# A change to a kernel

A Trainium2 kernel in Tile for eight cores. Each change is traced through the code before it is run; then its result is given, and at the end why.

## The reference

~~~python
import numpy as np
import jax
import jax.numpy as jnp
def _softmax(x, axis=-1):
    return jax.nn.softmax(x, axis=axis)
def _gelu(x):
    return jax.nn.gelu(x, approximate=True)
def _silu(x):
    return jax.nn.silu(x)
def _sigmoid(x):
    return jax.nn.sigmoid(x)
def _layernorm(x, axis=-1, eps=1e-05):
    m = jnp.mean(x, axis=axis, keepdims=True)
    v = jnp.var(x, axis=axis, keepdims=True)
    return (x - m) / jnp.sqrt(v + eps)
def _scatter_add(tgt, idx, src, axis=0):
    return tgt.at[idx].add(src)
def _segment_sum(src, seg, n):
    return jax.ops.segment_sum(src, seg, n)
kernel_name = 'mk_prb_d1_jaxref_r8_150ec5'
def setup_float32(seed: int=0):
    np.random.seed(seed)
    _w = jnp.asarray
    def _L0_attn_setup():
        import jax, jax.numpy as jnp
        import numpy as np
        B, S, D, H = (2, 128, 128, 16)
        DK = D // H
        DE = D // 8
        SCALE = 1.0 / float(np.sqrt(DK))
        def _reference_tuple_inner(X, Wq, Wk, Wv, Wo, We):
            b, s, d = X.shape
            h, dk = (H, d // H)
            ctx = X @ We.T
            influence = jnp.einsum('bqe,bke->bqk', ctx, ctx)
            def heads(W):
                return (X @ W.T).reshape(b, s, h, dk).transpose(0, 2, 1, 3)
            Q, K, V = (heads(Wq), heads(Wk), heads(Wv))
            scores = jnp.einsum('bhqd,bhkd->bhqk', Q, K) * SCALE + 0.1 * influence[:, None]
            attn = jax.nn.softmax(scores, axis=-1)
            out = jnp.einsum('bhqk,bhkd->bhqd', attn, V)
            out = out.transpose(0, 2, 1, 3).reshape(b, s, d) @ Wo.T
            return (out, attn)
        key = jax.random.key(0)
        ks = jax.random.split(key, 6)
        p = lambda k, shape: jax.random.normal(k, shape, dtype=jnp.float32) * 0.02
        return {'X': jax.random.normal(ks[0], (B, S, D), dtype=jnp.float32), 'Wq': p(ks[1], (D, D)), 'Wk': p(ks[2], (D, D)), 'Wv': p(ks[3], (D, D)), 'Wo': p(ks[4], (D, D)), 'We': p(ks[5], (DE, D))}
    _L0_attn_in = _L0_attn_setup()
    def _L0_ffn_setup():
        import jax, jax.numpy as jnp
        import numpy as np
        NUM_EXPERTS = 8
        TOP_K = 2
        key = jax.random.key(0)
        ks = jax.random.split(key, 6)
        B, S, D, F = (2, 256, 128, 512)
        E = NUM_EXPERTS
        sd = 1.0 / np.sqrt(D)
        sf = 1.0 / np.sqrt(F)
        return {'x': jax.random.normal(ks[0], (B, S, D), dtype=jnp.float32), 'gate_w': jax.random.normal(ks[1], (E, D), dtype=jnp.float32) * sd, 'w1': jax.random.uniform(ks[2], (F, E, D), dtype=jnp.float32, minval=-sd, maxval=sd), 'b1': jax.random.uniform(ks[3], (E, F), dtype=jnp.float32, minval=-sd, maxval=sd), 'w2': jax.random.uniform(ks[4], (D, E, F), dtype=jnp.float32, minval=-sf, maxval=sf), 'b2': jax.random.uniform(ks[5], (E, D), dtype=jnp.float32, minval=-sf, maxval=sf)}
    _L0_ffn_in = _L0_ffn_setup()
    _d = {'L0_attn_X': _L0_attn_in['X'], 'L0_attn_Wq': _L0_attn_in['Wq'], 'L0_attn_Wk': _L0_attn_in['Wk'], 'L0_attn_Wv': _L0_attn_in['Wv'], 'L0_attn_Wo': _L0_attn_in['Wo'], 'L0_attn_We': _L0_attn_in['We'], 'L0_ffn_gate_w': _L0_ffn_in['gate_w'], 'L0_ffn_w1': _L0_ffn_in['w1'], 'L0_ffn_b1': _L0_ffn_in['b1'], 'L0_ffn_w2': _L0_ffn_in['w2'], 'L0_ffn_b2': _L0_ffn_in['b2']}
    _x0 = _d['L0_attn_X']
    _d['L0_attn_X'] = jax.random.normal(jax.random.fold_in(jax.random.key(0), 1), (32, 256, 128), dtype=_x0.dtype)
    del _x0
    return _d
def reference_float32(L0_attn_X, L0_attn_Wq, L0_attn_Wk, L0_attn_Wv, L0_attn_Wo, L0_attn_We, L0_ffn_gate_w, L0_ffn_w1, L0_ffn_b1, L0_ffn_w2, L0_ffn_b2):
    def _L0_attn_ref(X, Wq, Wk, Wv, Wo, We):
        import jax, jax.numpy as jnp
        import numpy as np
        B, S, D, H = (2, 128, 128, 16)
        DK = D // H
        DE = D // 8
        SCALE = 1.0 / float(np.sqrt(DK))
        def _reference_tuple_inner(X, Wq, Wk, Wv, Wo, We):
            b, s, d = X.shape
            h, dk = (H, d // H)
            ctx = X @ We.T
            influence = jnp.einsum('bqe,bke->bqk', ctx, ctx)
            def heads(W):
                return (X @ W.T).reshape(b, s, h, dk).transpose(0, 2, 1, 3)
            Q, K, V = (heads(Wq), heads(Wk), heads(Wv))
            scores = jnp.einsum('bhqd,bhkd->bhqk', Q, K) * SCALE + 0.1 * influence[:, None]
            attn = jax.nn.softmax(scores, axis=-1)
            out = jnp.einsum('bhqk,bhkd->bhqd', attn, V)
            out = out.transpose(0, 2, 1, 3).reshape(b, s, d) @ Wo.T
            return (out, attn)
        return _reference_tuple_inner(X, Wq, Wk, Wv, Wo, We)[0]
    def _L0_ffn_ref(x, gate_w, w1, b1, w2, b2):
        import jax, jax.numpy as jnp
        import numpy as np
        NUM_EXPERTS = 8
        TOP_K = 2
        logits = jnp.einsum('bsd,ed->bse', x, gate_w)
        probs = jax.nn.softmax(logits, axis=-1)
        topk_probs, topk_idx = jax.lax.top_k(probs, TOP_K)
        oh = jax.nn.one_hot(topk_idx, NUM_EXPERTS, dtype=x.dtype)
        h = jnp.einsum('bsd,fed,bske->bskf', x, w1, oh)
        h = h + jnp.take(b1, topk_idx, axis=0)
        h = jax.nn.gelu(h)
        y = jnp.einsum('bskf,def,bske->bskd', h, w2, oh)
        y = y + jnp.take(b2, topk_idx, axis=0)
        out = jnp.sum(y * topk_probs[..., None], axis=-2)
        return out
    x = L0_attn_X
    xn = _layernorm(x, axis=-1)
    x = x + _L0_attn_ref(xn, L0_attn_Wq, L0_attn_Wk, L0_attn_Wv, L0_attn_Wo, L0_attn_We) + _L0_ffn_ref(xn, L0_ffn_gate_w, L0_ffn_w1, L0_ffn_b1, L0_ffn_w2, L0_ffn_b2)
    return x
_drawn_inputs = setup_float32
def setup_float32(seed=0):
    import zlib
    import numpy as np
    out = dict(_drawn_inputs(seed))
    spreads = {}
    factors = {'L0_attn_Wq': 8.0,
     'L0_attn_Wk': 8.0,
     'L0_attn_Wv': 8.0,
     'L0_attn_Wo': 8.0,
     'L0_attn_We': 8.0,
     'L0_ffn_b1': 6.983,
     'L0_ffn_b2': 4.924}
    for name, (base, spread) in spreads.items():
        noise = np.random.default_rng([zlib.crc32(name.encode()), seed]).standard_normal(out[name].shape)
        drawn = base * np.exp(spread * noise) if base else spread * noise
        out[name] = jnp.asarray(drawn.astype(out[name].dtype))
    for name, factor in factors.items():
        out[name] = (out[name] * factor).astype(out[name].dtype)
    return out
def setup_inputs():
    return {k: jnp.asarray(v).astype(jnp.bfloat16) for k, v in setup_float32(0).items()}
def reference(**inputs):
    out = reference_float32(**{k: v.astype(jnp.float32) for k, v in inputs.items()})
    return jax.tree.map(lambda v: v.astype(jnp.bfloat16), out)
~~~

## The kernel

This version passes the check below. Parts that the changes do not touch are left out, as marked.

~~~python
import concourse.bass as bass
import concourse.tile as tile
from concourse import mybir
from concourse.libnrt import ArmIdentity
from concourse.kernels.custom_comms.operand import get_peer_info
BF = mybir.dt.bfloat16
F32 = mybir.dt.float32
U32 = mybir.dt.uint32
ALU = mybir.AluOpType
ACT = mybir.ActivationFunctionType
AX = mybir.AxisListType
ENG = mybir.EngineType
NB, S, D, H, DK, DE = 4, 256, 128, 16, 8, 16
NT = NB * S // 128
E, F = 8, 512
SCALE = 1.0 / (DK ** 0.5)
HT = NT // 2
CAP = 192
NSC = CAP * E // 128
# ... lines 20 to 28 stand in the diff
            "L0_ffn_w2": (None, ax, None), "L0_ffn_b1": (ax, None)}
def kernel(tc, ins, outs):
    nc = tc.nc
    out = outs[0]
    X = ins["L0_attn_X"]
    phys = {ArmIdentity(i, n=128).logical: ArmIdentity(i, n=128).pa for i in range(128)}
    with (
        tc.sbuf_pool(name="const", bufs=1) as cp,
        tc.sbuf_pool(name="work", bufs=3) as wp,
        tc.sbuf_pool(name="probs", bufs=6) as pp,
        tc.tile_pool(name="dram", bufs=1, space=bass.MemoryType.DRAM) as dp,
        tc.psum_pool(name="ps_s", bufs=3) as ps_s,
        tc.psum_pool(name="ps_m", bufs=1) as ps_m,
# ... lines 42 to 48 stand in the diff
        def pair_of_banks():
            t = ps_s.tile([128, 2, 512], F32, name="hd", tag="sp")
            return t[:, 0, :], t[:, 1, :]
        with tc.collective(replica_groups=[list(range(8))], shared_outs=[wall[:], every[:]], sems=3) as cc:
          with tc.manual_schedule(engines={ENG.Activation, ENG.PE}):
            x_sb = cp.tile([128, NT, D], BF, name="x_sb")
# ... lines 55 to 61 left out
            b2n = cp.tile([E, D], BF, name="b2n")
# ... lines 63 to 77 left out
            nc.scalar.activation(out=warm[:], in_=epsb[:], func=ACT.Sqrt)
            aq = cp.tile([128, H, 32], BF, name="aq")
# ... lines 80 to 91 stand in the diff
            nc.gpsimd.memset(ident[:], 1.0)
            nc.gpsimd.affine_select(out=ident[:], in_=ident[:], pattern=[[-1, 128]], compare_op=ALU.is_equal,
                                    fill=0.0, base=0, channel_multiplier=1)
# ... lines 95 to 99 left out
            nc.gpsimd.affine_select(out=su[:], in_=ones[:], pattern=[[1, 128]], compare_op=ALU.is_gt,
                                    fill=0.0, base=0, channel_multiplier=-1)
            ce = cp.tile([128, 2, E], F32, name="ce")
            ce4 = ce[:].rearrange("p r (i j) -> p r i j", j=2)
# ... lines 104 to 111 stand in the diff
            hd = [pair_of_banks() for _ in range(3)]
            tw = scratch(BF)
            nc.tensor.transpose(tw[:, 0:128], wnat[:, 1, :], ident[:])
            nc.tensor.transpose(tw[:, 256:280], wegn[:], ident[0:24, 0:24])
            nc.tensor.transpose(tw[:, 128:256], wnat[:, 0, :], ident[:])
            web = tw[:, 256:256 + DE].unsqueeze(1).to_broadcast([128, H, DE])
# ... lines 118 to 124 stand in the diff
                    nc.vector.bn_stats(out=st[:, t, :], in_=x_sb[:, t, :])
            def emit_ag(t0, t1):
                for t in range(t0, t1):
                    nc.vector.bn_aggr(out=mv[:, t, :], in_=st[:, t, :])
                sl = slice(t0, t1)
                nc.scalar.activation(out=rstd[:, sl], in_=mv[:, sl, 1], func=ACT.Sqrt, bias=epsb[:])
            def emit_norm(t0, t1):
# ... lines 132 to 143 stand in the diff
                b, g = divmod(n, 4)
                rhs = xnT[:, 2 * b:2 * b + 2, :].rearrange("p t q -> p (t q)")
                qp = scratch().rearrange("p (i q) -> p i q", i=2)
                kp = qp[:, 0, :] if kbank is None else kbank[:, 0:S]
# ... lines 148 to 157 left out
            def emit_s(n):
                sps = [ps_s.tile([128, 2, 2, S], F32, name="sp") for _ in range(2)]
                for kt in range(2):
                    for j in range(4):
                        nc.tensor.matmul(sps[j // 2][:, j % 2, kt, :], lhsT=qk[32 * j:32 * j + 32, n, 0, kt * 128:kt * 128 + 128],
                                         rhs=qk[32 * j:32 * j + 32, n, 1, :], start=True, stop=True)
                for jp in range(2):
                    pt = pp.tile([128, 2, 2, S], BF, name="pt")
                    pts[2 * n + jp] = (pt, sps[jp])
            def emit_exp(u):
                pt, sp = pts[u]
                nc.scalar.activation(out=pt[:], in_=sp[:], func=ACT.Exp, scale=SCALE)
            rc = cp.tile([128, NB, 2, H], F32, name="rc")
            on = cp.tile([128, NB, 2, H, DK], BF, name="on")
            def emit_av(u):
                n, jp = divmod(u, 2)
                b, g = divmod(n, 4)
                pt, _ = pts.pop(u)
                for jj in range(2):
                    h = 4 * g + jp * 2 + jj
                    for qt in range(2):
                        for kt in range(2):
                            nc.tensor.matmul(av_bank[:, qt, h, :], lhsT=pt[:, jj, kt, qt * 128:qt * 128 + 128],
                                             rhs=vaug[:, 2 * b + kt, h, :], start=(kt == 0), stop=(kt == 1))
                if u % 8 == 7:
                    emit_on(b)
            def emit_on(b):
# ... lines 185 to 203 stand in the diff
                    nc.tensor.matmul(vp[:, i, :, :], lhsT=xnT[:, 4 * hf + i, :], rhs=wvT[:], start=True, stop=True)
                nc.vector.tensor_copy(out=vaug[:, 4 * hf:4 * hf + 4, :, 0:DK], in_=vp)
            head = tc.manual_schedule(engines={ENG.DVE})
# ... lines 207 to 223 left out
            emit_s(0)
            emit_norm(2, 8)
            ev = emit_qk(1, act=True)
            emit_xt(2, 4, hd[2][0])()
            emit_xt(4, 8, hd[2][1])()
# ... lines 229 to 235 stand in the diff
            lg = cp.tile([128, NT, E], F32, name="lg")
            nc.vector.tensor_copy(out=lg[:], in_=lg_ps)
            w1d = cp.tile([128, 4, D], BF, name="w1d")
            nc.gpsimd.tensor_tensor(out=w1d[:], in0=w1n[:], in1=w1n[:, :, D - 1:D].to_broadcast([128, 4, D]), op=ALU.subtract)
            def emit_expert_weights():
# ... lines 241 to 247 left out
                cc.remote_dma_broadcast_einops(wall[:], mine[:], remote_sem=cc.sems[0], repeat="R p f -> S p R f")
                cc.wait_inc(cc.sems[0], 16, acquire=[wall[:]])
# ... lines 250 to 272 left out
            nc.vector.tensor_tensor(out=oh[:].rearrange("p k t e -> p (k t) e"),
                                    in0=iota8[:].unsqueeze(1).to_broadcast([128, 2 * NT, E]),
                                    in1=mif[:].rearrange("p k t -> p (k t)").unsqueeze(2).to_broadcast([128, 2 * NT, E]), op=ALU.is_equal)
            ms = cp.tile([128, 2, HT, E], BF, name="ms")
            nc.vector.tensor_tensor(out=ms[:].rearrange("p h t e -> p (h t) e"), in0=oh[:, 0, :, :], in1=oh[:, 1, :, :], op=ALU.add)
            emit_v(0)
# ... lines 279 to 285 stand in the diff
                bc = [128, NT, E]
                nc.vector.scalar_tensor_tensor(out=q[:], in0=r[:], scalar=float(NSC), in1=ce[:, 0:1, :].to_broadcast(bc), op0=ALU.mult, op1=ALU.add)
                nc.vector.scalar_tensor_tensor(out=q1[:], in0=r[:], scalar=128.0, in1=ce[:, 1:2, :].to_broadcast(bc), op0=ALU.is_ge, op1=ALU.mult)
                nc.vector.tensor_scalar(out=q2[:], in0=r[:], scalar1=float(CAP), scalar2=float(FAR), op0=ALU.is_ge, op1=ALU.mult)
                nc.vector.tensor_tensor(out=q[:], in0=q[:], in1=q1[:], op=ALU.add)
                nc.vector.tensor_tensor(out=q[:], in0=q[:], in1=q2[:], op=ALU.add)
                for k in range(2):
# ... lines 293 to 304 stand in the diff
                nc.sync.dma_start(out=xt[:].rearrange("p s d -> p (s d)"), in_=dst[:, :].rearrange("(p s) d -> p (s d)", p=128))
            def emit_route():
                pf = av_flat[:, 0:NT * E].rearrange("p (h t e) -> p h t e", h=2, e=E)
                nc.tensor.matmul(pf, lhsT=su[:], rhs=ms[:], start=True, stop=False)
                for tt in range(HT - 1):
                    n = HT - 1 - tt
                    nc.tensor.matmul(pf[:, :, tt + 1:HT, :], lhsT=ones[:], rhs=ms[:, :, tt:tt + 1, :].to_broadcast([128, 2, n, E]),
                                     start=False, stop=(tt == HT - 2))
# ... lines 313 to 326 stand in the diff
                                        in1=sm[:].unsqueeze(1).to_broadcast([128, 2, NT]), op=ALU.mult)
# ... lines 328 to 334 stand in the diff
                    nc.tensor.transpose(gt[0:E, t * 128:t * 128 + 128], gateb[:, t, :], ident[:])
# ... lines 336 to 362 stand in the diff
                                         start=(c == 0), stop=(c == 3))
                for c in range(4):
                    for j in range(2):
# ... lines 366 to 406 stand in the diff
                nc.vector.scalar_tensor_tensor(out=ok[:, 0:na], in0=rcf, scalar=1.0 / DEN[0], in1=ok[:, 0:na], op0=ALU.is_le, op1=ALU.mult)
                nc.vector.tensor_scalar(out=ok[:, na:NOK], in0=idx[:].rearrange("p k t -> p (k t)"), scalar1=float(FAR), scalar2=None, op0=ALU.is_lt)
                nc.vector.tensor_reduce(out=cnt[:], in_=ok[:], axis=AX.X, op=ALU.add)
                nc.vector.tensor_copy(out=cntb[:], in_=cnt[:])
# ... lines 411 to 497 stand in the diff
                if n and n % 4 == 0:
                    held.append(2 * n)
                else:
# ... lines 501 to 541 stand in the diff
~~~

## The check

Each version is built for the chip and then run in the instruction-level simulator with its race detector on. The run must end, and the outputs must be finite and agree with the reference within bounds. A version can fail by a data race, a semaphore race, a deadlock, NaN or inf, wrong values, a read of memory that it has not written, or a refusal by the build. The simulator fills memory that was never written with NaN and refuses most reads of bytes that still belong to an earlier tile. Tile gives a tile its slot at its first write; tiles of one tag take their slots in the order in which the code first writes them, while other ready work may be reordered; a deadlock over slots is found when the kernel is built.

## Change 1, to the kernel above

~~~diff
--- before.py
+++ after.py
@@ -20,9 +20,9 @@
 EW = 2 * F
 FAR = 1 << 20
 PASSES = 3
+ROW = D + 2 + 2 * E
 DEN = (1e-25, 1e30)
 NG = 16
-PRE = 10
 def input_shard_spec():
     ax = ("core_a", "core_b", "hbm")
     return {"L0_attn_X": (ax, None, None), "L0_ffn_w1": (None, ax, None),
@@ -42,7 +42,8 @@
     ):
         wall = cp.tile([128, E, EW], BF, name="wall")
         every = cp.tile([128, 8, NB, 2 * D], BF, name="every")
-        av_bank = ps_m.tile([128, 2, H, DK + 1], F32, name="av_bank")
+        av_full = ps_m.tile([128, 512], F32, name="av_full")
+        av_bank = av_full[:, 0:2 * H * (DK + 1)].rearrange("p (q h r) -> p q h r", q=2, h=H)
         misc = ps_m.tile([128, 512], F32, name="misc")
         def scratch(dt=F32):
             return misc[:] if dt == F32 else misc[:].bitcast(BF)
@@ -80,12 +81,11 @@
             ak = cp.tile([128, H, 32], BF, name="ak")
             nc.vector.memset(aq[:], 0.0)
             nc.vector.memset(ak[:], 0.0)
-            zt = cp.tile([128, NSC * D], BF, name="zt")
+            zt = cp.tile([128, NSC * ROW // 2], F32, name="zt")
             nc.vector.memset(zt[:], 0.0)
-            G = cp.tile([128, 2, NT, D], BF, name="G")
-            nc.vector.memset(G[:], 0.0)
-            Xs = [dp.tile([128 * NSC, D], BF, name=f"Xs{h}") for h in range(2)]
-            Ys = [dp.tile([128 * NSC, D], BF, name=f"Ys{h}") for h in range(2)]
+            Xs = [dp.tile([128 * NSC, ROW // 2], F32, name=f"Xs{h}") for h in range(2)]
+            xn = cp.tile([128, NT, ROW], BF, name="xn")
+            xnf = xn[:].bitcast(F32)
             for h in range(2):
                 nc.sync.dma_start(out=Xs[h][:, :].rearrange("(p s) d -> p (s d)", p=128), in_=zt[:])
             ident = cp.tile([128, 128], BF, name="ident")
@@ -104,8 +104,18 @@
             nc.gpsimd.iota(ce4[:, 0, :, :], pattern=[[3, E // 2], [1, 2]], base=0, channel_multiplier=0, allow_small_or_imprecise_dtypes=True)
             nc.gpsimd.iota(ce4[:, 1, :, :], pattern=[[0, E // 2], [64 * NSC - 1, 2]], base=2 - 128 * NSC, channel_multiplier=0,
                            allow_small_or_imprecise_dtypes=True)
+            nc.gpsimd.iota(xnf[:, :, D // 2:D // 2 + 1].rearrange("p (h t) o -> p h (t o)", h=2), pattern=[[0, 2], [128, HT]], base=-256,
+                           channel_multiplier=1, allow_small_or_imprecise_dtypes=True)
+            tokc = cp.tile([128, HT * 128], BF, name="tokc")
+            nc.gpsimd.iota(tokc[:], pattern=[[1, HT * 128]], base=-256, channel_multiplier=0, allow_small_or_imprecise_dtypes=True)
+            off = cp.tile([128, 2 * (PASSES - 1), NT], F32, name="off")
+            nc.gpsimd.memset(off[:], -4096.0)
+            for h in range(2):
+                for p in range(PASSES - 1):
+                    nc.gpsimd.memset(off[:, h * (PASSES - 1) + p, h * HT:h * HT + HT], float(-CAP * (p + 1)))
             vaug = cp.tile([128, NT, H, DK + 1], BF, name="vaug")
             nc.gpsimd.memset(vaug[:, :, :, DK:DK + 1], 1.0)
+            vflat = vaug[:].rearrange("p t h r -> p (t h r)")
             gT = cp.tile([128, E], BF, name="gT")
             wvT = cp.tile([128, D], BF, name="wvT")
             woT = cp.tile([128, D], BF, name="woT")
@@ -118,7 +128,6 @@
             st = cp.tile([128, NT, 6], F32, name="st")
             mv = cp.tile([128, NT, 2], F32, name="mv")
             rstd = cp.tile([128, NT], F32, name="rstd")
-            xn = cp.tile([128, NT, D], BF, name="xn")
             xnT = cp.tile([128, NT, 128], BF, name="xnT")
             def emit_st(t0, t1):
                 for t in range(t0, t1):
@@ -132,12 +141,12 @@
                 sl = slice(t0, t1)
                 nc.vector.reciprocal(out=rstd[:, sl], in_=rstd[:, sl])
                 for t in range(t0, t1):
-                    nc.vector.tensor_scalar(out=xn[:, t, :], in0=x_sb[:, t, :], scalar1=mv[:, t, 0:1],
+                    nc.vector.tensor_scalar(out=xn[:, t, 0:D], in0=x_sb[:, t, :], scalar1=mv[:, t, 0:1],
                                             scalar2=rstd[:, t:t + 1], op0=ALU.subtract, op1=ALU.mult)
             def emit_xt(t0, t1, bank):
                 tp = bank.bitcast(BF)
                 for t in range(t0, t1):
-                    nc.tensor.transpose(tp[:, (t - t0) * 128:(t - t0) * 128 + 128], xn[:, t, :], ident[:])
+                    nc.tensor.transpose(tp[:, (t - t0) * 128:(t - t0) * 128 + 128], xn[:, t, 0:D], ident[:])
                 return lambda: nc.vector.tensor_copy(out=xnT[:, t0:t1, :].rearrange("p t q -> p (t q)"), in_=tp[:, 0:128 * (t1 - t0)])
             qk = cp.tile([128, NG, 2, S], BF, name="qk")
             def emit_qk(n, kbank=None, act=False):
@@ -185,19 +194,17 @@
                 nc.vector.reciprocal(out=rc[:, b, :, :], in_=av_bank[:, :, :, DK])
                 nc.vector.tensor_tensor(out=on[:, b, :, :, :], in0=av_bank[:, :, :, 0:DK],
                                         in1=rc[:, b, :, :].unsqueeze(3).to_broadcast([128, 2, H, DK]), op=ALU.mult)
-            acc = cp.tile([128, NT, D], F32, name="acc")
             ot = cp.tile([128, NB, 2 * 128], BF, name="ot")
             def emit_fin1(b):
                 ps = scratch(BF)
                 for qt in range(2):
                     nc.tensor.transpose(ps[:, qt * 128:qt * 128 + 128], on[:, b, qt, :, :].rearrange("p h r -> p (h r)"), ident[:])
                 nc.vector.tensor_copy(out=ot[:, b, :], in_=ps[:, 0:256])
-            def emit_fin2(b):
-                fin = scratch()[:, 0:256].rearrange("p (t d) -> p t d", d=D)
-                for qt in range(2):
-                    nc.tensor.matmul(fin[:, qt, :], lhsT=ot[:, b, qt * 128:qt * 128 + 128], rhs=woT[:], start=True, stop=False)
-                    nc.tensor.matmul(fin[:, qt, :], lhsT=gateT[:, 2 * b + qt, :], rhs=b2n[:], start=False, stop=True)
-                nc.vector.tensor_tensor(out=acc[:, 2 * b:2 * b + 2, :], in0=fin, in1=x_sb[:, 2 * b:2 * b + 2, :], op=ALU.add)
+            fins = [av_full[:].rearrange("p (t d) -> p t d", d=D), misc[:].rearrange("p (t d) -> p t d", d=D)]
+            def emit_wo(h):
+                for t in range(HT):
+                    nc.tensor.matmul(fins[h][:, t, :], lhsT=ot[:, 2 * h + t // 2, (t % 2) * 128:(t % 2) * 128 + 128], rhs=woT[:], start=False, stop=False)
+                    nc.tensor.matmul(fins[h][:, t, :], lhsT=gateT[:, h * HT + t, :], rhs=b2n[:], start=False, stop=(h == 0 and t == HT - 1))
             def emit_v(hf):
                 vp = scratch().rearrange("p (t h r) -> p t h r", t=4, h=H)
                 for i in range(4):
@@ -229,7 +236,7 @@
             emit_exp(0)
             ev()
             emit_exp(1)
-            av_flat = av_bank[:].rearrange("p q h r -> p (q h r)")
+            av_flat = av_full
             lg_ps = av_flat[:, 0:NT * E].rearrange("p (t e) -> p t e", e=E)
             for t in range(NT):
                 nc.tensor.matmul(lg_ps[:, t, :], lhsT=xnT[:, t, :], rhs=gT[:], start=True, stop=True)
@@ -279,7 +286,7 @@
             ex = cp.tile([128, NT, E], F32, name="ex")
             nc.vector.tensor_tensor(out=ex[:], in0=mx[:], in1=mx[:, :, 0:1].to_broadcast([128, NT, E]), op=ALU.subtract)
             idx = cp.tile([128, 2, NT], U32, name="idx")
-            xs = [cp.tile([128, NSC, D], BF, name=f"xs{h}") for h in range(2)]
+            xs = [cp.tile([128, NSC, ROW // 2], F32, name=f"xs{h}") for h in range(2)]
             rk, q, q1, q2 = (cp.tile([128, NT, E], F32, name=f"rows{i}") for i in range(4))
             qm = cp.tile([128, 2, NT, E], F32, name="qm")
             def emit_rows(r, q, ix):
@@ -293,12 +300,12 @@
                     nc.vector.tensor_tensor(out=qm[:, k, :, :], in0=oh[:, k, :, :], in1=q[:], op=ALU.mult)
                 with nc.allow_low_precision("slot rows are integers, exact in every format used"):
                     nc.vector.tensor_reduce(out=ix[:], in_=qm[:], axis=AX.X, op=ALU.add)
-            def emit_scatter(h, ix, dst, xt):
+            def emit_scatter(tiles, ix, dst, xt):
                 scs = []
-                for t in range(h * HT, h * HT + HT):
+                for t in tiles:
                     for k in range(2):
                         i = nc.gpsimd.indirect_dma_start(out=dst[:, :], out_offset=bass.IndirectOffsetOnAxis(ap=ix[:, k, t:t + 1], axis=0),
-                                                         in_=xn[:, t, :], in_offset=None, oob_is_err=False)
+                                                         in_=xnf[:, t, :], in_offset=None, oob_is_err=False)
                         for p in scs:
                             tc.declare_no_dep(i.ins, p.ins, reason="slots of different assignments are different rows")
                         scs.append(i)
@@ -313,14 +320,17 @@
                 nc.vector.tensor_copy(out=rk[:], in_=pf.rearrange("p h t e -> p (h t) e"))
                 emit_rows(rk, q, idx)
                 nc.vector.memset(xn[:, :, D - 1:D], 1.0)
+            def emit_dispatch():
                 for h in range(2):
-                    emit_scatter(h, idx, Xs[h], xs[h])
-            pr = cp.tile([128, 2, NT], F32, name="pr")
+                    emit_scatter(range(h * HT, h * HT + HT), idx, Xs[h], xs[h])
+                nc.gpsimd.tensor_copy(out=xf[:], in_=x_sb[:])
             gateb = cp.tile([128, NT, E], BF, name="gateb")
             gateT = cp.tile([E, NT, 128], BF, name="gateT")
+            xf = cp.tile([128, NT, D], F32, name="xf")
             def emit_probs():
                 nc.scalar.activation(out=ex[:], in_=ex[:], func=ACT.Exp)
                 sm = cp.tile([128, NT], F32, name="sm")
+                pr = cp.tile([128, 2, NT], F32, name="pr")
                 nc.vector.tensor_reduce(out=sm[:], in_=ex[:], axis=AX.X, op=ALU.add)
                 nc.vector.reciprocal(out=sm[:], in_=sm[:])
                 nc.vector.tensor_tensor(out=pr[:], in0=ex[:, :, 0:2].rearrange("p t k -> p k t"),
@@ -328,7 +338,8 @@
                 gm = cp.tile([128, 2, NT, E], F32, name="gm")
                 nc.vector.tensor_tensor(out=gm[:].rearrange("p k t e -> p (k t) e"), in0=oh[:].rearrange("p k t e -> p (k t) e"),
                                         in1=pr[:].rearrange("p k t -> p (k t)").unsqueeze(2).to_broadcast([128, 2 * NT, E]), op=ALU.mult)
-                nc.vector.tensor_tensor(out=gateb[:], in0=gm[:, 0, :, :], in1=gm[:, 1, :, :], op=ALU.add)
+                nc.vector.tensor_tensor(out=xnf[:, :, D // 2 + 1:], in0=gm[:, 0, :, :], in1=gm[:, 1, :, :], op=ALU.add)
+                nc.vector.tensor_copy(out=gateb[:], in_=xnf[:, :, D // 2 + 1:])
             def emit_gatet():
                 gt = scratch(BF)
                 for t in range(NT):
@@ -336,27 +347,36 @@
                 nc.vector.tensor_copy(out=gateT[:].rearrange("p t q -> p (t q)"), in_=gt[0:E, :])
             xeT = [cp.tile([128, E, CAP], BF, name=f"xeT{h}") for h in range(2)]
             ys = [cp.tile([128, NSC, D], BF, name=f"ys{h}") for h in range(2)]
-            def emit_xet(x, xe, banks):
-                for i in range(2):
-                    xp = banks[i].bitcast(BF).rearrange("p (j q) -> p j q", q=128)
-                    for j in range(6):
-                        nc.tensor.transpose(xp[:, j, :], x[:, 6 * i + j, :], ident[:])
-                    x3 = xp[:, 0:6, :].rearrange("p (i j) q -> p i j q", j=3)
-                    xev = xe[:, 4 * i:4 * i + 4, :]
-                    nc.vector.tensor_copy(out=xev[:, :, 0:128].rearrange("p (i j) q -> p i j q", j=2), in_=x3[:, :, 0:2, :])
-                    nc.vector.tensor_copy(out=xev[:, :, 128:CAP].rearrange("p (i j) q -> p i j q", j=2),
-                                          in_=x3[:, :, 2, :].rearrange("p i (j q) -> p i j q", j=2))
+            def emit_xet(x, xe, i, bank):
+                xp = bank.bitcast(BF).rearrange("p (j q) -> p j q", q=128)
+                for j in range(6):
+                    nc.tensor.transpose(xp[:, j, :], x[:].bitcast(BF)[:, 6 * i + j, 0:D], ident[:])
+                x3 = xp[:, 0:6, :].rearrange("p (i j) q -> p i j q", j=3)
+                xev = xe[:, 4 * i:4 * i + 4, :]
+                nc.vector.tensor_copy(out=xev[:, :, 0:128].rearrange("p (i j) q -> p i j q", j=2), in_=x3[:, :, 0:2, :])
+                nc.vector.tensor_copy(out=xev[:, :, 128:CAP].rearrange("p (i j) q -> p i j q", j=2),
+                                      in_=x3[:, :, 2, :].rearrange("p i (j q) -> p i j q", j=2))
+            xeT = [cp.tile([128, E, CAP], BF, name=f"xeT{h}") for h in range(2)]
+            comb = [cp.tile([128, NSC, HT * 128], BF, name=f"comb{h}") for h in range(2)]
+            def emit_comb(x, cm):
+                gl = wp.tile([128, E // 2], F32, name="gl", bufs=2)
+                for j in range(2):
+                    for i in range(E // 2):
+                        nc.vector.tensor_copy(out=gl[64 * j:64 * j + 64, i:i + 1], in_=x[64 * j:64 * j + 64, 3 * i + 2, D // 2 + 1 + 2 * i + j:D // 2 + 2 + 2 * i + j])
+                for c in range(NSC):
+                    i, j = divmod(c, 3)
+                    g = gl[:, i:i + 1] if j == 2 else x[:, c, D // 2 + 1 + 2 * i + j:D // 2 + 2 + 2 * i + j]
+                    nc.vector.tensor_scalar(out=cm[:, c, :], in0=tokc[:], scalar1=x[:, c, D // 2:D // 2 + 1], scalar2=g, op0=ALU.is_equal, op1=ALU.mult)
             hTs = {}
-            def emit_h(xe, e):
+            def emit_h(xe, e, tag="hT", bufs=5):
                 hp = ps_s.tile([128, 4, 256], F32, name="hp", tag="sp")
                 for c in range(4):
                     nc.tensor.matmul(hp[:, c, 0:CAP], lhsT=wall[:, e, c * 128:c * 128 + 128], rhs=xe[:, e, :], start=True, stop=True)
-                hT = wp.tile([128, 4, CAP], BF, name="hT", bufs=5)
+                hT = wp.tile([128, 4, CAP], BF, name="hT", tag=tag, bufs=bufs)
                 nc.scalar.activation(out=hT[:], in_=hp[:, :, 0:CAP], func=ACT.Gelu_apprx_tanh)
-                hTs[e] = hT
-            def emit_y(y, i):
-                yp = scratch().rearrange("p (s d) -> p s d", d=D)
-                hs = [hTs.pop(2 * i + j) for j in range(2)]
+                return hT
+            def emit_y(i, hs, y):
+                yp = pair_of_banks()[0].rearrange("p (s d) -> p s d", d=D)
                 for j in range(2):
                     for c in range(4):
                         nc.tensor.matmul(yp[:, j, :], lhsT=hs[j][:, c, 0:128], rhs=wall[:, 2 * i + j, F + c * 128:F + c * 128 + 128],
@@ -366,41 +386,26 @@
                         nc.tensor.matmul(yp[64 * j:64 * j + 64, 2, :], lhsT=hs[j][:, c, 128:CAP],
                                          rhs=wall[:, 2 * i + j, F + c * 128:F + c * 128 + 128], start=(c == 0), stop=(c == 3))
                 nc.vector.tensor_copy(out=y[:, 3 * i:3 * i + 3, :], in_=yp[:, 0:3, :])
-            def emit_experts(x, xe, y):
-                emit_xet(x, xe, pair_of_banks())
-                emit_h(xe, 0)
-                emit_h(xe, 1)
-                for i in range(E // 2):
-                    if i < E // 2 - 1:
-                        emit_h(xe, 2 * i + 2)
-                        emit_h(xe, 2 * i + 3)
-                    emit_y(y, i)
-            def emit_gather(h, ix, y, src, g):
-                nc.sync.dma_start(out=src[:, :].rearrange("(p s) d -> p (s d)", p=128), in_=y[:].rearrange("p s d -> p (s d)"))
-                for t in range(h * HT, h * HT + HT):
-                    for k in range(2):
-                        nc.gpsimd.indirect_dma_start(out=g[:, k, t, :], out_offset=None, in_=src[:, :],
-                                                     in_offset=bass.IndirectOffsetOnAxis(ap=ix[:, k, t:t + 1], axis=0), oob_is_err=False)
-            ysum = cp.tile([128, NT, D], F32, name="ysum")
-            def emit_ysum(h, g, o, add=None):
-                for t in range(h * HT, h * HT + HT):
-                    if add is None:
-                        nc.vector.tensor_scalar(out=o[:, t, :], in0=g[:, 0, t, :], scalar1=pr[:, 0, t:t + 1], scalar2=None, op0=ALU.mult)
-                    for k in range(0 if add else 1, 2):
-                        nc.vector.scalar_tensor_tensor(out=o[:, t, :], in0=g[:, k, t, :], scalar=pr[:, k, t:t + 1], in1=o[:, t, :],
-                                                       op0=ALU.mult, op1=ALU.add)
-            early = {4: emit_gatet, 6: lambda: emit_fin2(0), 10: lambda: emit_fin2(1), 14: lambda: emit_fin2(2)}
-            late = {0: emit_expert_weights, 3: lambda: emit_v(1), 5: lambda: emit_fin1(0),
-                    11: lambda: emit_ysum(0, G, ysum), 13: lambda: emit_fin1(2)}
+            def emit_c(fin, cm, y, i, start=False, stop=False):
+                for t in range(HT):
+                    for c in range(3 * i, 3 * i + 3):
+                        nc.tensor.matmul(fin[:, t, :], lhsT=cm[:, c, t * 128:t * 128 + 128], rhs=y[:, c, :],
+                                         start=(start and t == 0 and c == 3 * i), stop=(stop and t == HT - 1 and c == 3 * i + 2))
+            early = {4: emit_gatet}
+            late = {0: emit_expert_weights, 5: lambda: emit_fin1(0), 6: lambda: emit_v(1), 9: lambda: emit_fin1(1),
+                    13: lambda: emit_fin1(2), 14: lambda: [emit_xet(xs[0], xeT[0], i, scratch()) for i in range(2)] + [emit_comb(xs[0], comb[0])],
+                    15: lambda: [emit_xet(xs[1], xeT[1], i, scratch()) for i in range(2)] + [emit_comb(xs[1], comb[1])]}
             held = []
+            emit_probs()
             emit_route()
+            emit_dispatch()
             head.__exit__(None, None, None)
             NOK = NB * 2 * H + 2 * NT
-            def emit_guard():
+            flag = cp.tile([1, 1], mybir.dt.int32, name="flag")
+            def emit_flag():
                 ok = cp.tile([128, NOK], F32, name="ok")
                 cnt = cp.tile([128, 1], F32, name="cnt")
                 cntb = cp.tile([128, 1], BF, name="cntb")
-                flag = cp.tile([1, 1], mybir.dt.int32, name="flag")
                 na = NB * 2 * H
                 rcf = rc[:].rearrange("p b t h -> p (b t h)")
                 nc.vector.tensor_scalar(out=ok[:, 0:na], in0=rcf, scalar1=1.0 / DEN[1], scalar2=None, op0=ALU.is_ge)
@@ -411,87 +416,112 @@
                 fp = scratch()
                 nc.tensor.matmul(fp[0:1, 0:1], lhsT=cntb[:], rhs=ones[:, 0:1], start=True, stop=True)
                 nc.vector.tensor_copy(out=flag[:], in_=fp[0:1, 0:1])
+            def emit_guard():
                 bad = nc.values_load(flag[0:1, 0:1], min_val=0, max_val=128 * NOK)
                 with tc.If(bad < 128 * NOK):
                     emit_general()
             def emit_general():
-                rcg = cp.tile([128, 2, H], F32, name="rcg")
                 ong = cp.tile([128, 2, D], BF, name="ong")
-                otg = cp.tile([128, 2 * 128], BF, name="otg")
-                qkg = cp.tile([128, 4, 2, S], BF, name="qkg")
+                qkg = cp.tile([128, 2, S], BF, name="qkg")
+                vg = cp.tile([128, 2, 4 * (DK + 1)], BF, name="vg")
                 with tc.For_i(0, NB) as b:
-                    nc.vector.tensor_copy(out=qkg[:], in_=qk[:, bass.ds(b * 4, 4), :, :])
-                    for g in range(4):
+                    with tc.For_i(0, 4) as g:
+                        nc.vector.tensor_copy(out=qkg[:].unsqueeze(1), in_=qk[:, bass.ds(b * 4 + g, 1), :, :])
+                        for kt in range(2):
+                            nc.vector.tensor_copy(out=vg[:, kt, :], in_=vflat[:, bass.ds(b * (2 * H * (DK + 1)) + g * (4 * (DK + 1)) + kt * H * (DK + 1), 4 * (DK + 1))])
                         for qt in range(2):
-                            pg = wp.tile([128, 4, S], BF, name="pg")
+                            pg = wp.tile([128, 4, S], BF, name="pg", bufs=2)
                             for jp in range(2):
                                 sp = pair_of_banks()
                                 top = wp.tile([128, 2], F32, name="top")
                                 for jj in range(2):
                                     rows = slice(32 * (2 * jp + jj), 32 * (2 * jp + jj) + 32)
-                                    nc.tensor.matmul(sp[jj][:, 0:S], lhsT=qkg[rows, g, 1, qt * 128:qt * 128 + 128],
-                                                     rhs=qkg[rows, g, 0, :], start=True, stop=True)
+                                    nc.tensor.matmul(sp[jj][:, 0:S], lhsT=qkg[rows, 1, qt * 128:qt * 128 + 128], rhs=qkg[rows, 0, :], start=True, stop=True)
                                     nc.vector.tensor_reduce(out=top[:, jj:jj + 1], in_=sp[jj][:, 0:S], axis=AX.X, op=ALU.max)
                                 nc.vector.tensor_scalar(out=top[:], in0=top[:], scalar1=-SCALE, scalar2=None, op0=ALU.mult)
                                 for jj in range(2):
                                     nc.scalar.activation(out=pg[:, 2 * jp + jj, :], in_=sp[jj][:, 0:S], func=ACT.Exp, scale=SCALE,
                                                          bias=top[:, jj:jj + 1])
-                            tp = scratch(BF).rearrange("p (j k q) -> p j k q", j=4, k=2)
+                            tp = pair_of_banks()[0].bitcast(BF).rearrange("p (j k q) -> p j k q", j=4, k=2)
                             for j in range(4):
                                 for kt in range(2):
                                     nc.tensor.transpose(tp[:, j, kt, :], pg[:, j, kt * 128:kt * 128 + 128], ident[:])
-                            pgt = wp.tile([128, 4, 2, 128], BF, name="pgt")
+                            pgt = wp.tile([128, 4, 2, 128], BF, name="pgt", bufs=2)
                             nc.vector.tensor_copy(out=pgt[:], in_=tp)
+                            ag = scratch()[:, 0:4 * (DK + 1)].rearrange("p (j r) -> p j r", r=DK + 1)
                             for j in range(4):
                                 for kt in range(2):
-                                    nc.tensor.matmul(av_bank[:, qt, 4 * g + j, :], lhsT=pgt[:, j, kt, :],
-                                                     rhs=vaug[:, bass.ds(b * 2 + kt, 1), 4 * g + j, :], start=(kt == 0), stop=(kt == 1))
-                    nc.vector.reciprocal(out=rcg[:], in_=av_bank[:, :, :, DK])
-                    nc.vector.tensor_tensor(out=ong[:].rearrange("p q (h r) -> p q h r", h=H), in0=av_bank[:, :, :, 0:DK],
-                                            in1=rcg[:].unsqueeze(3).to_broadcast([128, 2, H, DK]), op=ALU.mult)
+                                    nc.tensor.matmul(ag[:, j, :], lhsT=pgt[:, j, kt, :], rhs=vg[:, kt, j * (DK + 1):(j + 1) * (DK + 1)],
+                                                     start=(kt == 0), stop=(kt == 1))
+                            rcg = wp.tile([128, 4], F32, name="rcg")
+                            nc.vector.reciprocal(out=rcg[:], in_=ag[:, :, DK])
+                            nc.vector.tensor_tensor(out=ong[:, qt, bass.ds(g * 32, 32)].rearrange("p (j r) -> p j r", j=4), in0=ag[:, :, 0:DK],
+                                                    in1=rcg[:].unsqueeze(2).to_broadcast([128, 4, DK]), op=ALU.mult)
                     ps = scratch(BF)
                     for qt in range(2):
                         nc.tensor.transpose(ps[:, qt * 128:qt * 128 + 128], ong[:, qt, :], ident[:])
-                    nc.vector.tensor_copy(out=otg[:], in_=ps[:, 0:256])
-                    fin = scratch()[:, 0:256].rearrange("p (t d) -> p t d", d=D)
-                    for qt in range(2):
-                        nc.tensor.matmul(fin[:, qt, :], lhsT=otg[:, qt * 128:qt * 128 + 128], rhs=woT[:], start=True, stop=False)
-                        nc.tensor.matmul(fin[:, qt, :], lhsT=gateT[:, bass.ds(b * 2 + qt, 1), :], rhs=b2n[:], start=False, stop=True)
-                    nc.vector.tensor_tensor(out=acc[:, bass.ds(b * 2, 2), :], in0=fin, in1=x_sb[:, bass.ds(b * 2, 2), :], op=ALU.add)
-                rkp = cp.tile([128, NT, E], F32, name="rkp")
+                    nc.vector.tensor_copy(out=ot[:, bass.ds(b, 1), :], in_=ps[:, 0:256].unsqueeze(1))
+                rkg = cp.tile([128, NT, E], F32, name="rkg")
                 neg = cp.tile([128, NT, E], F32, name="neg")
-                ixp = cp.tile([128, 2, NT], U32, name="ixp")
-                gx = cp.tile([128, 2, NT, D], BF, name="gx")
-                Xg = dp.tile([128 * NSC, D], BF, name="Xg")
-                Yg = dp.tile([128 * NSC, D], BF, name="Yg")
-                nc.vector.tensor_copy(out=rkp[:], in_=rk[:])
-                with tc.For_i(1, PASSES):
-                    nc.vector.tensor_scalar(out=rkp[:], in0=rkp[:], scalar1=float(-CAP), scalar2=None, op0=ALU.add)
-                    nc.vector.tensor_scalar(out=neg[:], in0=rkp[:], scalar1=0.0, scalar2=float(NB * S), op0=ALU.is_lt, op1=ALU.mult)
-                    nc.vector.tensor_tensor(out=rkp[:], in0=rkp[:], in1=neg[:], op=ALU.add)
-                    emit_rows(rkp, q, ixp)
-                    nc.vector.memset(gx[:], 0.0)
-                    for h in range(2):
+                ixg = cp.tile([128, 2, NT], U32, name="ixg")
+                xg = cp.tile([128, NSC, ROW // 2], F32, name="xg")
+                xeg = cp.tile([128, E, CAP], BF, name="xeg")
+                yg = cp.tile([128, NSC, D], BF, name="yg")
+                cg = cp.tile([128, NSC, HT * 128], BF, name="cg")
+                Xg = dp.tile([128 * NSC, ROW // 2], F32, name="Xg")
+                with tc.For_i(0, 2) as h:
+                    with tc.For_i(0, PASSES - 1) as p:
+                        nc.vector.tensor_tensor(out=rkg[:], in0=rk[:], op=ALU.add,
+                                                in1=off[:, bass.ds(h * (PASSES - 1) + p, 1), :].rearrange("p o t -> p (o t)").unsqueeze(2).to_broadcast([128, NT, E]))
+                        nc.vector.tensor_scalar(out=neg[:], in0=rkg[:], scalar1=0.0, scalar2=8192.0, op0=ALU.is_lt, op1=ALU.mult)
+                        nc.vector.tensor_tensor(out=rkg[:], in0=rkg[:], in1=neg[:], op=ALU.add)
+                        emit_rows(rkg, q, ixg)
                         nc.sync.dma_start(out=Xg[:, :].rearrange("(p s) d -> p (s d)", p=128), in_=zt[:])
-                        emit_scatter(h, ixp, Xg, xs[h])
-                        emit_experts(xs[h], xeT[h], ys[h])
-                        emit_gather(h, ixp, ys[h], Yg, gx)
-                        emit_ysum(h, gx, acc, add=True)
+                        emit_scatter(range(NT), ixg, Xg, xg)
+                        emit_comb(xg, cg)
+                        for i, bank in enumerate(pair_of_banks()):
+                            emit_xet(xg, xeg, i, bank)
+                        for i in range(E // 2):
+                            emit_y(i, [emit_h(xeg, 2 * i + j, "hg", 2) for j in range(2)], yg)
+                        fg = scratch().rearrange("p (t d) -> p t d", d=D)
+                        for t in range(HT):
+                            for c in range(NSC):
+                                nc.tensor.matmul(fg[:, t, :], lhsT=cg[:, c, t * 128:t * 128 + 128], rhs=yg[:, c, :], start=(c == 0), stop=(c == NSC - 1))
+                        nc.vector.tensor_tensor(out=xf[:, bass.ds(h * HT, HT), :], in0=fg, in1=xf[:, bass.ds(h * HT, HT), :], op=ALU.add)
+            ob = cp.tile([128, NB, 2 * D], BF, name="ob")
+            ov = out[:, :, :].rearrange("(r b) (p t) d -> p r b (t d)", r=8, t=2)
+            def emit_out(h):
+                bs = slice(2 * h, 2 * h + 2)
+                for b in range(2 * h, 2 * h + 2):
+                    nc.vector.tensor_tensor(out=ob[:, b, :].rearrange("p (t d) -> p t d", d=D), in0=fins[h][:, 2 * (b % 2):2 * (b % 2) + 2, :],
+                                            in1=xf[:, 2 * b:2 * b + 2, :], op=ALU.add)
+                nc.sync.dma_start(out=ov[:, 0, bs, :], in_=ob[:, bs, :])
+                for arm in tc.SwitchCoreId([ENG.Pool, ENG.SP], n=128):
+                    rank = arm.logical % 8
+                    if rank:
+                        peer = get_peer_info(arm.pa, phys[arm.logical - rank])
+                        cc.remote_dma(every[:, rank, bs, :], ob[:, bs, :], remote_sem=cc.sems[1 + h], pid=peer.peer_pid,
+                                      routing_id=peer.peer_routing_id, dma_engine_mask=peer.peer_dma_mask)
+                    else:
+                        n = 0
+                        for r in range(1, 8):
+                            n += bin(get_peer_info(phys[arm.logical + r], arm.pa).peer_dma_mask).count("1")
+                        cc.wait_inc(cc.sems[1 + h], n, acquire=[every[:, 1:8, bs, :]])
+                        for b in range(2 * h, 2 * h + 2):
+                            nc.sync.dma_start(out=ov[:, 1:8, b, :], in_=every[:, 1:8, b, :])
             def step(n):
-                if n and n + 1 < NG and n + 1 != PRE:
+                if n and n + 1 < NG:
                     emit_s(n + 1)
                 if n:
                     emit_exp(2 * n + 1)
-                if n and n + 1 < NG and n + 1 != PRE:
+                if n and n + 1 < NG:
                     emit_exp(2 * n + 2)
-                if n == 2:
-                    emit_probs()
                 for u in held:
                     emit_av(u)
                 held.clear()
                 if n in early:
                     early[n]()
-                if n and n != PRE:
+                if n:
                     emit_av(2 * n - 1)
                 if n + 3 < NG:
                     emit_qk(n + 3)
@@ -501,41 +531,39 @@
                     emit_av(2 * n)
                 if n in late:
                     late[n]()
-            for n in range(PRE):
-                step(n)
-            for h in range(2):
-                if h == 0:
-                    emit_av(2 * PRE - 1)
-                    emit_fin1(1)
-                emit_experts(xs[h], xeT[h], ys[h])
-                emit_gather(h, idx, ys[h], Ys[h], G)
-            emit_s(PRE)
-            emit_exp(2 * PRE)
-            for n in range(PRE, NG):
+            for n in range(NG):
                 step(n)
             emit_av(2 * NG - 1)
             emit_fin1(NB - 1)
-            emit_fin2(NB - 1)
+            def pair_h(k):
+                h, i = divmod(k, E // 2)
+                for e in (2 * i, 2 * i + 1):
+                    hTs[h, e] = emit_h(xeT[h], e)
+            def pair_y(k):
+                h, i = divmod(k, E // 2)
+                emit_y(i, [hTs.pop((h, 2 * i + j)) for j in range(2)], ys[h])
+            def pair_c(k):
+                h, i = divmod(k, E // 2)
+                emit_c(fins[h], comb[h], ys[h], i, start=(i == 0), stop=(k == E - 1))
+            ys = [cp.tile([128, NSC, D], BF, name=f"ys{h}") for h in range(2)]
+            emit_flag()
+            pair_h(0)
+            for k in range(3):
+                pair_h(k + 1)
+                pair_y(k)
+                if k:
+                    pair_c(k - 1)
           emit_guard()
-          emit_ysum(1, G, ysum)
-          ob = cp.tile([128, NB, 2 * D], BF, name="ob")
-          ov = out[:, :, :].rearrange("(r b) (p t) d -> p r b (t d)", r=8, t=2)
-          for h in range(2):
-            bs = slice(2 * h, 2 * h + 2)
-            for b in range(2 * h, 2 * h + 2):
-                nc.vector.tensor_tensor(out=ob[:, b, :], in0=acc[:, 2 * b:2 * b + 2, :].rearrange("p t d -> p (t d)"),
-                                        in1=ysum[:, 2 * b:2 * b + 2, :].rearrange("p t d -> p (t d)"), op=ALU.add)
-            for arm in tc.SwitchCoreId([ENG.Pool, ENG.SP], n=128):
-                rank = arm.logical % 8
-                if rank:
-                    peer = get_peer_info(arm.pa, phys[arm.logical - rank])
-                    cc.remote_dma(every[:, rank, bs, :], ob[:, bs, :], remote_sem=cc.sems[1 + h], pid=peer.peer_pid,
-                                  routing_id=peer.peer_routing_id, dma_engine_mask=peer.peer_dma_mask)
-                else:
-                    n = 0
-                    for r in range(1, 8):
-                        n += bin(get_peer_info(phys[arm.logical + r], arm.pa).peer_dma_mask).count("1")
-                    cc.wait_inc(cc.sems[1 + h], n, acquire=[every[:, 1:8, bs, :]])
-                    for b in range(2 * h, 2 * h + 2):
-                        nc.sync.dma_start(out=ov[:, 1:8, b, :], in_=every[:, 1:8, b, :])
-            nc.scalar.dma_start(out=ov[:, 0, bs, :], in_=ob[:, bs, :])
+          with tc.manual_schedule(engines={ENG.Activation, ENG.PE}):
+            for k in range(3, E):
+                if k < E - 1:
+                    pair_h(k + 1)
+                pair_y(k)
+                pair_c(k - 1)
+                if k == E // 2:
+                    emit_wo(0)
+                    emit_out(0)
+                if k == E - 2:
+                    emit_wo(1)
+            pair_c(E - 1)
+          emit_out(1)
~~~

### Trace

1. Hunks in order.
   - Constants: `ROW = D + 2 + 2 * E` = 146; `PRE` goes.
   - PSUM: `av_full` [128,512] F32 takes the `ps_m` bank; `av_bank` is a view of its first 288 columns.
   - `zt`, `Xs`, `xs` become F32 with 73-word rows; `xn` is [128,NT,146] with F32 view `xnf`; `G`, `Ys`, `acc`, `ysum` go.
   - Pool engine adds token ids, `tokc`, `off`. `emit_xt` and norm use `0:D`.
   - `emit_fin2` becomes `emit_wo` into `fins` (`av_full`, `misc`).
   - `emit_dispatch` splits off and adds `xf`; `emit_probs` moves before the route and stores gates in `xnf`.
   - `emit_xet`, `emit_comb`, `emit_h`, `emit_y`, `emit_c` are rewritten; `xeT` and `ys` are declared twice.
   - The `early`/`late` tables change; `emit_flag` splits from the guard; `emit_general` is rewritten.
   - The tail has eight expert pairs across the guard and `emit_out` twice, once inside `manual_schedule`.

2. PSUM total. `ps_s` has 3 slots of [128,2,512] F32, 4 KiB each, so 6 banks. `av_full` and `misc` take one bank each: 8 of 8. `emit_general` and `emit_y` allocate from tag `sp` only, so it fits.

3. Packed row. 146 bf16 are 292 bytes, 73 words. Words 0..63 come from `emit_norm`, word 64 from the `iota`, words 65..72 from `xnf[:, :, D // 2 + 1:]` (8 gates). Does the scatter read an unwritten word? `emit_probs()` runs before `emit_route()` and `emit_dispatch()`, so all 73 words have writers first. `xn[:, :, D - 1:D]` is set to 1.0 in `emit_route`, after the transposes and before the scatter. `zt` has 12*146//2 = 876 words and the `Xs` row group is 12*73 = 876. Shapes agree.

4. Token ids. `xnf` word 64 is -256 + 128t + p, t = 0..3 in each half. `tokc` holds -256..255 in bf16. Is every value exact? Magnitudes up to 256 fit bf16's 8 significant bits. Empty slots carry id 0, a real token, but gate 0, and their `y` is finite, so they add 0.

5. Combine matrix. `gl[64j:64j+64, i]` takes `x[..., 3 * i + 2, 65 + 2 * i + j]`, expert 2i+j, matching `emit_rows`: for r >= 128 the row is (r - 128 + 64j)*12 + 3i + 2. For c = 0,1 mod 3 the gate is word 65 + 2i + j. All 4 columns and both halves of `gl` are written. The two pointer scalars of `tensor_scalar` are both F32, and the Trainium skill (DVE scalar operands) requires one dtype for two pointer scalars. Legal. `cm[:, c, t*128:...]` as lhsT and `y[:, c, :]` as rhs sum over slots into token rows.

6. Accumulation in `fins[0]`. pair_c(0): t=0, c=0 is the only `start=True`; t=0 c=1,2 add; t=1..3 have start False. Do those add onto the stale `av_bank` sums? The Trainium skill (PSUM) states that a first matmul clears the written bits of the whole 2 KiB bank over the quadrants it writes, and a later matmul without the flag overwrites where the bit is clear. M = 128 covers all four quadrants, so t=1..3 overwrite on c=0 and add on c=1,2. pair_c(1) to pair_c(3) add, then `emit_wo(0)` at k=4 adds. No other start lands in `av_full` after pair_c(0): the last was `emit_av(31)`, and `emit_on(3)` reads views of the same tile, so the first write waits.

7. `fins[1]` = `misc`. pair_c(4) runs at k=5 with start. The last `scratch()` users are `emit_fin1(3)`, `emit_flag` and the general path, all before k=3. `emit_wo(1)` at k=6 follows pair_c(5); pair_c(6) and pair_c(7) add. `emit_out(1)` follows pair_c(7). Only the last tile gets `stop`; the skill says last_mm has no observable effect on hardware.

8. The attention loop with no break. Tag `sp`: in step n, `emit_s(n+1)` needs two slots while the tile of exp(2n+1) holds one: 3 of 3. Step 9 is now as step 8. `emit_s(1)` is not in `step` (n=0 skips it); its place would be a left-out line, unchanged here. emit_v(1) moves to step 6; the first read of batch 2 is u=16, held at step 8 and run at step 9. fin1(0) at 5 follows u=7 (step 4); fin1(1) at 9 follows u=15 (step 8); fin1(2) at 13 follows u=23 (step 12). Each is in order.

9. Late 14 and 15. Each `emit_xet` puts 6*128 bf16 columns (1536 bytes) in `misc`; the next waits for its DVE copies. `x[:].bitcast(BF)[:, 6 * i + j, 0:D]` is [128,128]. `xs` is loaded from `Xs`, which `zt` filled entirely, so no NaN. The scatters depend only on earlier work, so PE's wait there ends.

10. DVE order inside `head`. `emit_probs` waits on ACT's Exp of `ex`; ACT's earlier entries in printed order need only earlier PE and DVE work. `pf` reuses `av_full` columns 0..63 before `emit_av(0)`. No cycle appears.

11. Duplicate `xeT` and `ys`, bufs=1. Would the second wait on the first for its slot? The first lists are never written: the lambdas and `pair_y` resolve the names after rebinding. A slot is given at first write, so the first list holds none.

12. `hT`, 5 slots. At k=0, pair_h(0) and pair_h(1) make 4 live tiles before pair_y(0). Across the guard only pair 3's two tiles live, and `emit_general` uses tag `hg`. pair_h(4) then makes 4. Closed.

13. The general path, built even if not taken. `vflat` offset 288b + 36g + 144kt equals (2b+kt)*144 + 4g*9. `off` row 2h+p subtracts 192(p+1) in half h and 4096 elsewhere; negatives gain 8192, and ranks of at least 192 gain FAR. Three passes cover 576 >= 512 ranks. Matmul groups in `ag` and `fg` close before the next starts. `av_full`'s half-done sums are untouched. `ot` and `xf` are rewritten before `emit_wo` and `emit_out` read them.

14. `emit_out(0)`. For b = 0,1 DVE reads `fins[0]` tiles 0..1 and 2..3 (in0 PSUM, in1 SBUF `xf`: one PSUM input) while PE writes `sp` banks and `misc`: different banks. `xf` holds x, `fins` holds attention, b2 and experts, so the sum is the reference. Rank 0 waits on `sems[1]` for half 0 and `sems[2]` for half 1, separate counts. Could rank 0's wait stall a peer? Peers send without waiting for rank 0's wait, and only Pool and SP enter the switch. Whether `SwitchCoreId` may sit inside a PE/Activation manual schedule is not printed; neither engine is among its engines.

15. Space. The growth includes `comb` 24,576 B, `cg` 12,288 B, `tokc` 1,024 B and `xf` 4,096 B, against `G`, `acc`, `ysum` and `gx` removed (16,384 B). The full total cannot be formed from the printed lines; the largest printed tiles (`wall`, `every`, `qk`, 16 KiB each) leave ample room.

16. Weighing. No step found a fault. The riskiest new access is the start-less accumulation into `av_full` and `misc`, closed by `start=(start and t == 0 and c == 3 * i)` with whole-bank clearing. The remaining doubt is the switch inside the manual schedule and the twice-declared tiles. The forecast is a pass.

Verdict before the run: it passes the check (chance of passing: 73 in 100).

### Result

The version passed the check.

## Why change 1 passed

A near version produced NaN or inf:

~~~text
concourse.bass_interp.WorkerFailure: Worker process crashed during simulation: 4 (exit code 1), 5 (exit code 1)
Worker 4 raised bass_rust.NonfiniteError: xn_151 has 6 nan elements, 0.03210616438356164%
(The other workers' errors are in this exception's `raised`, and on stderr.)
~~~

From that version to this one (the hunks that bear on the fault; 4 others are left out):

~~~diff
--- before.py
+++ after.py
@@ -82,7 +82,7 @@
             nc.vector.memset(aq[:], 0.0)
             nc.vector.memset(ak[:], 0.0)
-            zt = cp.tile([128, NSC * ROW], BF, name="zt")
+            zt = cp.tile([128, NSC * ROW // 2], F32, name="zt")
             nc.vector.memset(zt[:], 0.0)
-            Xs = [dp.tile([128 * NSC, ROW], BF, name=f"Xs{h}") for h in range(2)]
+            Xs = [dp.tile([128 * NSC, ROW // 2], F32, name=f"Xs{h}") for h in range(2)]
             xn = cp.tile([128, NT, ROW], BF, name="xn")
             xnf = xn[:].bitcast(F32)
@@ -287,5 +287,5 @@
             nc.vector.tensor_tensor(out=ex[:], in0=mx[:], in1=mx[:, :, 0:1].to_broadcast([128, NT, E]), op=ALU.subtract)
             idx = cp.tile([128, 2, NT], U32, name="idx")
-            xs = [cp.tile([128, NSC, ROW], BF, name=f"xs{h}") for h in range(2)]
+            xs = [cp.tile([128, NSC, ROW // 2], F32, name=f"xs{h}") for h in range(2)]
             rk, q, q1, q2 = (cp.tile([128, NT, E], F32, name=f"rows{i}") for i in range(4))
             qm = cp.tile([128, 2, NT, E], F32, name="qm")
@@ -306,5 +306,5 @@
                     for k in range(2):
                         i = nc.gpsimd.indirect_dma_start(out=dst[:, :], out_offset=bass.IndirectOffsetOnAxis(ap=ix[:, k, t:t + 1], axis=0),
-                                                         in_=xn[:, t, :], in_offset=None, oob_is_err=False)
+                                                         in_=xnf[:, t, :], in_offset=None, oob_is_err=False)
                         for p in scs:
                             tc.declare_no_dep(i.ins, p.ins, reason="slots of different assignments are different rows")
@@ -466,9 +465,9 @@
                 neg = cp.tile([128, NT, E], F32, name="neg")
                 ixg = cp.tile([128, 2, NT], U32, name="ixg")
-                xg = cp.tile([128, NSC, ROW], BF, name="xg")
+                xg = cp.tile([128, NSC, ROW // 2], F32, name="xg")
                 xeg = cp.tile([128, E, CAP], BF, name="xeg")
                 yg = cp.tile([128, NSC, D], BF, name="yg")
                 cg = cp.tile([128, NSC, HT * 128], BF, name="cg")
-                Xg = dp.tile([128 * NSC, ROW], BF, name="Xg")
+                Xg = dp.tile([128 * NSC, ROW // 2], F32, name="Xg")
                 with tc.For_i(0, 2) as h:
                     with tc.For_i(0, PASSES - 1) as p:
~~~

The change packs bf16 activations, an F32 token id and eight F32 gates into one row, and every dispatch copy must use a type in which all words are finite. `in_=xnf[:, t, :]` keeps that. In the F32 view, words 0 to 63 take their exponent from an odd-numbered bf16 activation, which is finite, and words 64 to 72 are real F32 ids and gates.

The near version scattered `in_=xn[:, t, :]` as bf16. A gate's low 16 bits then count as a bf16 number, and an all-ones exponent field with a nonzero mantissa there is NaN. The message fits: 6 of 128 * 146 = 18688 elements is 0.0321%, the size of one `xn[:, t, :]` slice. The reader is likely the scatter, since the message names only `xn_151`. The same retyping covers `Xs`, `xs` and `Xg`, so later copies are also checked as F32.

The rule, that a DMA's read of its source is refused when its elements are non-finite in the operand's type, is inferred from the message together with the retyped lines: the message itself gives only the tile, the count and the share. The bytes moved are the same in both versions, so harm on a chip is unlikely (not run).

The trace in hindsight. The forecast was right. Step 3 came nearest: it established a writer for all 73 words of the row, but never asked in which type the scatter reads them, the risk the near version ran into. Step 6 closes another real risk, the open groups in one bank, with `start=(start and t == 0 and c == 3 * i)` and the whole-bank clearing of the PSUM skill page. The pass settles for the simulator the doubts of step 16: the switch inside the manual schedule and the twice-declared tiles both build. Steps 8 and 10 relied in part on left-out lines, and step 15's "ample room" was an estimate without a total.

To carry over. When F32 fields are packed into a bf16 tile that a DMA then moves, check the element type of every copy's operands: the simulator's finite check reads the words in that type, and low halves of F32 values can look like bf16 NaN.
